# A change to a kernel

A Trainium2 kernel in raw Bass. Each change is traced through the code before it is run; then its result is given, and at the end why.

## The inputs

From the reference program:

~~~python
kernel_name = 'mk_prb_d1_jaxref_r8_0a79ff'
_drawn_inputs = setup_inputs
def setup_inputs(seed: int=0):
    np.random.seed(seed)
    _w = jnp.asarray
    def _L0_attn_setup():
        import jax, jax.numpy as jnp
        import numpy as np
        D_MODEL = 128
        N_HEADS = 16
        D_HEAD = 64
        LAMBDA_INIT = 0.8
        key = jax.random.key(seed)
        ks = jax.random.split(key, 6)
        B, S = (2, 256)
        std = 0.02
        x = jax.random.normal(ks[0], (B, S, D_MODEL), dtype=jnp.float32)
        Wq = jax.random.normal(ks[1], (D_MODEL, 2 * N_HEADS * D_HEAD), dtype=jnp.float32) * std
        Wk = jax.random.normal(ks[2], (D_MODEL, 2 * N_HEADS * D_HEAD), dtype=jnp.float32) * std
        Wv = jax.random.normal(ks[3], (D_MODEL, 2 * N_HEADS * D_HEAD), dtype=jnp.float32) * std
        Wo = jax.random.normal(ks[4], (N_HEADS * D_HEAD, D_MODEL), dtype=jnp.float32) * std
        lq1 = jnp.zeros((D_HEAD,), dtype=jnp.float32)
        lk1 = jnp.zeros((D_HEAD,), dtype=jnp.float32)
        lq2 = jnp.zeros((D_HEAD,), dtype=jnp.float32)
        lk2 = jnp.zeros((D_HEAD,), dtype=jnp.float32)
        return {'x': x, 'Wq': Wq, 'Wk': Wk, 'Wv': Wv, 'Wo': Wo, 'lq1': lq1, 'lk1': lk1, 'lq2': lq2, 'lk2': lk2}
    _L0_attn_in = _L0_attn_setup()
    def _L0_ffn_setup():
        import jax, jax.numpy as jnp
        import numpy as np
        T, Z, D_DIM = (8, 256, 128)
        N_EXP, P_SLOT, H = (64, 32, 128)
        LN_EPS = 1e-05
        key = jax.random.key(seed)
        k = jax.random.split(key, 5)
        s = 0.02
        return {'x': jax.random.normal(k[0], (T, Z, D_DIM), dtype=jnp.float32), 'phi_w': jax.random.normal(k[1], (N_EXP * P_SLOT, D_DIM), dtype=jnp.float32) * s, 'phi_b': jax.random.normal(k[2], (N_EXP * P_SLOT,), dtype=jnp.float32) * s, 'expert_w': jax.random.normal(k[3], (N_EXP, D_DIM, H), dtype=jnp.float32) * s, 'expert_b': jax.random.normal(k[4], (N_EXP, H), dtype=jnp.float32) * s}
    _L0_ffn_in = _L0_ffn_setup()
    _d = {'L0_attn_x': _L0_attn_in['x'], 'L0_attn_Wq': _L0_attn_in['Wq'], 'L0_attn_Wk': _L0_attn_in['Wk'], 'L0_attn_Wv': _L0_attn_in['Wv'], 'L0_attn_Wo': _L0_attn_in['Wo'], 'L0_attn_lq1': _L0_attn_in['lq1'], 'L0_attn_lk1': _L0_attn_in['lk1'], 'L0_attn_lq2': _L0_attn_in['lq2'], 'L0_attn_lk2': _L0_attn_in['lk2'], 'L0_ffn_phi_w': _L0_ffn_in['phi_w'], 'L0_ffn_phi_b': _L0_ffn_in['phi_b'], 'L0_ffn_expert_w': _L0_ffn_in['expert_w'], 'L0_ffn_expert_b': _L0_ffn_in['expert_b']}
    _x0 = _d['L0_attn_x']
    _d['L0_attn_x'] = jax.random.normal(jax.random.fold_in(jax.random.key(seed), 1), (16, 256, 128), dtype=_x0.dtype)
    del _x0
    return _d
def setup_inputs(seed=0):
    import zlib
    import numpy as np
    out = dict(_drawn_inputs(seed))
    spreads = {'L0_attn_lq1': (0.0, 2.0),
     'L0_attn_lk1': (0.0, 2.0),
     'L0_attn_lq2': (0.0, 0.8),
     'L0_attn_lk2': (0.0, 0.8)}
    factors = {'L0_attn_Wq': 8.0,
     'L0_attn_Wk': 8.0,
     'L0_attn_Wv': 8.0,
     'L0_attn_Wo': 8.0,
     'L0_ffn_phi_b': 64.0,
     'L0_ffn_phi_w': 8.0,
     'L0_ffn_expert_w': 8.0,
     'L0_ffn_expert_b': 55.394}
    for name, (base, spread) in spreads.items():
        noise = np.random.default_rng([zlib.crc32(name.encode()), seed]).standard_normal(out[name].shape)
        drawn = base * np.exp(spread * noise) if base else spread * noise
        out[name] = jnp.asarray(drawn.astype(out[name].dtype))
    for name, factor in factors.items():
        out[name] = (out[name] * factor).astype(out[name].dtype)
    return out
~~~

## The kernel

This version passes the check below. Parts that the changes do not touch are left out, as marked.

~~~python
from contextlib import ExitStack
import numpy as np
import concourse.bass as bass
from concourse import mybir
from concourse.alu_op_type import AluOpType as ALU
F32 = mybir.dt.float32
F32R = mybir.dt.float32r
BF16 = mybir.dt.bfloat16
ACT = mybir.ActivationFunctionType
AX = mybir.AxisListType
P = 128
NB, S, D = 16, 256, 128
NT = NB * S
NTT = NT // P
DH = 64
NH = 16
NHH = 2 * NH
G = 4
NG = NHH // G
GV = G * DH
NPAIR = NB // 2
PT = 2 * S
NU = NG * NPAIR
NV = 2 * NU
NE, NP_, NS_ = 64, 32, 2048
NST = NS_ // P
BK = 512
EB = BK // NP_
# ... lines 29 to 34 left out
ITER = NTT
EW = NE // 8
def wait(eng, sem, value):
    if value > 0:
        eng.wait_ge(sem, value)
# ... lines 40 to 49 left out
def load_projections(eng, env, g):
    raw = env["a_raw"][:].rearrange("p (n s r d) -> p n s r d", n=2, s=2, r=2)
    for n, name in enumerate(("wq", "wk")):
# ... lines 53 to 60 left out
def value_halves(env):
    for n, scale in enumerate((OUT_SCALE, env["neg_lam"][:])):
        cols = slice(n * P, (n + 1) * P)
        yield scale, env["v_raw"][:, cols], [w[:, cols] for w in env["v_w"]]
def projections_high(nc, act, env, g):
    act.wait_ge(env["a_raw_in"], 32 * (g + 1))
    nc.scalar.activation(env["a_w"][0][:], env["a_raw"][:], ACT.Copy).then_inc(env["a_hi"], 1)
# ... lines 68 to 75 left out
def values_low(nc, dve, env, g):
    for n, (scale, src, dst) in enumerate(value_halves(env)):
# ... lines 78 to 80 left out
def output_high(nc, act, env, g):
    act.wait_ge(env["wo_raw_in"], 32 * (g + 1))
    nc.scalar.activation(env["wo_w"][0][:], env["wo_raw"][:], ACT.Copy).then_inc(env["wo_hi"], 1)
# ... lines 84 to 87 left out
def setup_phase(nc, env):
    NBANK = 6
    with ExitStack() as ctx:
        def sb(name, shape, dt=F32):
            return ctx.enter_context(nc.sbuf_tensor(name, shape, dt))
        def sem(name):
            return ctx.enter_context(nc.semaphore(name))
        phi_w = sb("phi_w", [P, NST, D])
# ... lines 96 to 100 left out
        stats = sb("stats", [P, NTT, 6])
        mv = sb("mv", [P, NTT, 2])
        var = sb("var", [P, NTT])
        root = sb("root", [P, NTT])
        rstd = sb("rstd", [P, NTT])
        quot = sb("quot", [P, NTT])
        shift = sb("shift", [P, NTT])
        ps = ctx.enter_context(nc.psum_tensor("ps_setup", [P, NBANK, BK], F32))
        x_loaded = [sem(f"x_loaded{c}") for c in range(4)]
        loaded = {n: sem("loaded_" + n) for n in ("phi", "l")}
        s_const = sem("s_const")
        job_done = sem("job_done")
        hi_out = sem("hi_out")
        lo_out = sem("lo_out")
        ln_step = sem("ln_step")
        var_root = sem("var_root")
        xn_dve, xn_act = sem("xn_dve"), sem("xn_act")
        lam_step = sem("lam_step")
        lam_exp = sem("lam_exp")
# ... lines 120 to 122 left out
        QT = NTT // 4
        N_DVE = 5
        jobs = [("phi", i) for i in range(4)] + [("x", i) for i in range(8)]
        def parts(kind, i):
            return [t[:, i * BK:(i + 1) * BK] for t in (phiT if kind == "phi" else xT)]
        block = ctx.enter_context(nc.Block())
        @block.sync
        def _(sp):
# ... lines 131 to 133 left out
            for i, v in enumerate(("lq1", "lk1", "lq2", "lk2")):
# ... lines 135 to 148 left out
        def _(pool):
# ... lines 150 to 157 left out
            nc.gpsimd.memset(env["xt_acc"][:], 0.0)
        @block.scalar
        def _(act):
# ... lines 161 to 165 left out
            def take_hi(n):
                act.wait_ge(job_done, n + 1)
                nc.scalar.activation(parts(*jobs[n])[0], ps[:, n % NBANK, :], ACT.Copy).then_inc(hi_out, 1)
            act.wait_ge(ln_step, 1)
            nc.scalar.activation(root[:], var[:], ACT.Sqrt).then_inc(var_root, 1)
# ... lines 171 to 176 left out
            for t in range(4 * N_DVE, NTT):
                ins = nc.scalar.activation(x_sb[:, t, :], x_sb[:, t, :], ACT.Identity, bias=shift[:, t:t + 1],
                                           scale=rstd[:, t:t + 1])
                if t % 4 == 3:
                    ins.then_inc(xn_act, 1)
# ... lines 182 to 187 left out
        def _(dve):
            for half in range(2):
                tiles = range(half * NTT // 2, (half + 1) * NTT // 2)
                for t in tiles:
                    if t % QT == 0:
                        dve.wait_ge(x_loaded[t // QT], 16)
                    nc.vector.bn_stats(stats[:, t, :], x_sb[:, t, :])
                dve.drain()
                for t in tiles:
                    nc.vector.bn_aggr(mv[:, t, :], stats[:, t, :])
            dve.drain()
            nc.vector.tensor_scalar(var[:], mv[:, :, 1], EPS, None, ALU.add).then_inc(ln_step, 1)
# ... lines 200 to 206 left out
            nc.vector.tensor_tensor(quot[:], quot[:], var[:], ALU.mult).then_inc(ln_step, 1)
# ... lines 208 to 216 left out
            for t in range(4 * N_DVE):
                ins = nc.vector.tensor_scalar(x_sb[:, t, :], x_sb[:, t, :], mv[:, t, 0:1], rstd[:, t:t + 1],
                                              ALU.subtract, ALU.mult)
                if t % 4 == 3:
                    ins.then_inc(xn_dve, 1)
# ... lines 222 to 237 left out
        def _(pe):
            pe.wait_ge(s_const, 4)
            for n, (kind, i) in enumerate(jobs):
# ... lines 241 to 254 left out
def main_phase(nc, env):
    with ExitStack() as ctx:
        def sb(name, shape, dt=F32):
            return ctx.enter_context(nc.sbuf_tensor(name, shape, dt))
        def psum(name, banks):
            return ctx.enter_context(nc.psum_tensor(name, [P, banks, BK], F32))
        def sem(name):
            return ctx.enter_context(nc.semaphore(name))
        o_t = [sb(f"o_t{h}", [P, PT], F32R) for h in range(2)]
        qk = [sb(f"qk{q}", [P, 4, PT]) for q in range(2)]
        v_sb = [sb(f"v_sb{q}", [P, 4, GV]) for q in range(2)]
        e0 = [sb(f"e0{q}", [P, G, P]) for q in range(2)]
        e1 = [sb(f"e1{q}", [P, G, S]) for q in range(2)]
        pT = sb("pT", [P, 3, BK])
        neg_max = sb("neg_max", [P, 2, 2 * G])
        total = sb("total", [P, 2, 2 * G])
        inv = sb("inv", [P, 2, 2 * G])
        fxn = sb("fxn", [P, D])
        logit, disp = env["logit"], env["disp"]
        gmax = sb("gmax", [P, 4, EB])
        dsum = sb("dsum", [P, 4, EB])
        dinv = sb("dinv", [P, 4, EB])
# ... lines 277 to 283 stand in the diff
            sem(n) for n in ("qk_mm", "v_mm", "lg_mm", "xt_mm", "t_mm", "av_mm", "wo_mm"))
        s_mm = [sem(f"s_mm{k}") for k in range(3)]
        odd_half = sem("odd_half")
        qk_dve, qk_act, v_out, lg_out, xt_out, t_out, o_hi, o_lo, wo_out = (
            sem(n) for n in ("qk_dve", "qk_act", "v_out", "lg_out", "xt_out", "t_out", "o_hi", "o_lo", "wo_out"))
        max_done, exp_done, inv_done, norm_done = (sem(n) for n in ("max_done", "exp_done", "inv_done", "norm_done"))
        g_done, d_sub, d_exp, d_sum, d_inv, d_norm = (
# ... lines 291 to 304 stand in the diff
        P_BANK = (0, 1, "t0", "t1")
        V_BANK = (0, 1)
        T_BANK = ("t0", "t1", "s2")
        WO_BANK, LG_BANK = "t0", 0
        c_stored = [[sem(f"c_stored{r}{j}") for j in range(4)] for r in range(2)]
        SB = (1, 2, 0)
        def xt_bank(t, j):
            return j % 2 if t == LAST else 1
        def slot_of(i):
            return 2 * (i % 2) + i // 2
        def bank_of(buf, t, j):
            return buf[:, (t % 2) * NS_ + j * BK:(t % 2) * NS_ + (j + 1) * BK]
        def by_expert(ap):
# ... lines 318 to 321 left out
        xT, phiT, o_acc, xt_acc = env["xT"], env["phiT"], env["o_acc"], env["xt_acc"]
# ... lines 323 to 327 left out
        def run(step):
            for it in range(ITER + 2):
# ... lines 330 to 332 left out
        def _(sp):
            def load_xs(unit, q, pair):
                if not live(unit, NU):
# ... lines 336 to 339 left out
            def load_tile(it):
                if live(it, NTT):
                    wait(sp, xt_mm, 4 * it)
                    wait(sp, lg_mm, 4 * (it + 1))
                if live(it + 1, NTT):
                    for h in range(2):
                        sp.dma_start(f32(fx[h][:]), f32(xT[h][:, (it + 1) * P:(it + 2) * P])).then_inc(fx_in, 16)
                if live(it, NTT):
                    sp.dma_start(fxn[:], x_sb[:, it, :]
                                 ).then_inc(fxn_in, 16)
            def store_weights(t, j):
                if live(t, NTT):
                    sp.wait_ge(c_exp, 4 * t + j + 1)
                    sp.dma_start(c_dram[t, j], bank_of(logit, t, j)).then_inc(c_stored[t % 2][j], 16)
            def iteration(it, kk, g):
                load_xs(2 * it + 2, 0, (2 * kk + 2) % NPAIR)
                store_weights(*back(it, 0, 6))
                store_weights(*back(it, 1, 6))
                if live(g + 1, NG):
# ... lines 359 to 367 left out
                store_weights(*back(it, 2, 6))
                store_weights(*back(it, 3, 6))
                load_tile(it)
            for it in range(ITER - 1):
                iteration(it, it % PER, it // PER)
            for q in range(2):
                sp.wait_ge(xs_in[q], 16 * NU)
            sp.wait_ge(fx_in, 32 * NTT)
            def load_experts(c):
                sp.dma_start(expert_weights(env, EW * c, EW), env["expert_w"][EW * c:EW * (c + 1)].rearrange(
                    "n d h -> d n h")).then_inc(env["ew_in"], 16)
            for c in range(7):
                load_experts(c)
            for n in range(2):
                load_weights(sp, env, n)
            iteration(ITER - 1, (ITER - 1) % PER, (ITER - 1) // PER)
            sp.wait_ge(fxn_in, 16 * NTT)
            load_experts(7)
            sp.wait_ge(xt_mm, 4 * LAST)
            per_tile = env["expert_b"].rearrange("(t r) h -> r t h", r=4)
# ... lines 388 to 395 stand in the diff
        @block.tensor
        def _(pe):
            last_use = {}
            def take_bank(b, by, count):
                if b in last_use:
                    wait(pe, *last_use[b])
                last_use[b] = (by, count)
                return BANKS[b]
            def transposes(v, q, k):
                if k == 0:
                    pe.wait_ge(norm_done, v + 1)
                bank = take_bank(T_BANK[k], t_out, 3 * v + k + 1)
                for i in range(4):
# ... lines 409 to 416 left out
            def scores(v, j, unit):
# ... lines 418 to 421 left out
                def head(i, tile):
                    rows, c0 = slice((i % 2) * DH, (i % 2 + 1) * DH), b * S
                    queries = qk[q][rows, i // 2, c0 + tile * P:c0 + (tile + 1) * P]
                    keys = qk[q][rows, 2 + i // 2, c0:c0 + (tile + 1) * P]
                    if tile == 0:
                        out = ps_s[:, 0, i * P:(i + 1) * P]
                    else:
                        out = ps_s[:, 1 + i % 2, (i // 2) * S:(i // 2 + 1) * S]
# ... lines 430 to 445 left out
            def logits(t, j):
                pe.wait_ge(fx_in, 32 * (t + 1))
                out = take_bank(LG_BANK, lg_out, 4 * t + j + 1)
                product3(pe, out, fx[0][:], fx[1][:], phiT[0][:, j * BK:(j + 1) * BK],
                         phiT[1][:, j * BK:(j + 1) * BK]).then_inc(lg_mm, 1)
            def dispatch(t, j):
# ... lines 452 to 454 left out
                out = take_bank(xt_bank(t, j), xt_out, 4 * t + j + 1)
                pe.matmul(out, fxn[:], bank_of(disp, t, j), start=True, stop=True).then_inc(xt_mm, 1)
            def output(v, j, unit):
# ... lines 458 to 462 left out
                for part in range(3):
                    for i in range(G) if part == 2 else (2 * part, 2 * part + 1):
                        rows, cols = slice((i % 2) * DH, (i % 2 + 1) * DH), slice(i * DH, (i + 1) * DH)
                        if part < 2:
                            mm = pe.matmul(ps_o[rows, 0, b * S:(b + 1) * S], v_sb[q][:, 2 * b, cols],
                                           pT[:, part, (i % 2) * S:(i % 2 + 1) * S],
                                           start=(b == 0 and part == 0), stop=False, skip_group_check=True)
# ... lines 470 to 482 left out
            def make_v(unit, q, g, half, b):
# ... lines 484 to 487 left out
                for i in range(2):
                    w = slice((2 * half + i) * P, (2 * half + i + 1) * P)
                    mm = product3(pe, out[:, i * GV:(i + 1) * GV], xs[q][0][:, w], xs[q][1][:, w], v_w[0][:], v_w[1][:])
                mm.then_inc(v_mm, 1)
            def times_wo(unit, g, b):
                pe.wait_ge(env["wo_hi"], g + 1)
                pe.wait_ge(env["wo_lo"], g + 1)
                pe.wait_ge(o_hi, unit + 1)
                pe.wait_ge(o_lo, unit + 1)
                out = take_bank(b, wo_out, unit + 1)
                product3(pe, out, wo_w[0][:], wo_w[1][:], o_t[0][:], o_t[1][:]).then_inc(wo_mm, 1)
            def step(it, j, g, kk):
                v = 4 * it + j
                unit = 2 * it + j // 2
                if live(v - 2, NV):
                    for k in range(3):
                        transposes(v - 2, j % 2, k)
                if j % 2 == 1:
                    if live(unit + 1, NU):
                        for i in range(G):
                            project(unit + 1, (j // 2 + 1) % 2, g + 1 if (kk, j) == (PER - 1, 3) else g, i, P_BANK[i])
                else:
                    if live(unit, NU):
                        for half in range(2):
                            make_v(unit, (j // 2) % 2, g, half, V_BANK[half])
                    if live(unit - 2, NU) and v != NV + 2:
                        times_wo(unit - 2, g - 1 if kk == 0 else g, WO_BANK)
                if live(v, NV):
                    scores(v, j, unit)
                if v == NV + 1:
                    dispatch(LAST, 1)
                if live(v - 2, NV):
                    output(v - 2, (j + 2) % 4, unit - 1)
                if live(it, NTT):
# ... lines 522 to 546 stand in the diff
                        mm = pe.matmul(free_banks[c][NP_ * r:NP_ * (r + 1), (t % 4) * P:(t % 4 + 1) * P],
                                       xhT[:, t * P + NP_ * r:t * P + NP_ * (r + 1)],
                                       expert_weights(env, e, 1)[:, 0, :], start=True, stop=True,
                                       skip_group_check=True)
                mm.then_inc(y_mm, 1)
        @block.scalar
        def _(act):
            def transposed_out(v, q, k):
                if live(v, NV):
                    act.wait_ge(t_mm, 3 * v + k + 1)
                    wait(act, av_mm, v)
                    nc.scalar.activation(pT[:, k, :], BANKS[T_BANK[k]], ACT.Copy).then_inc(t_out, 1)
            def softmax_exp(v, j):
# ... lines 560 to 563 left out
                for n, k in enumerate(SB):
                    for i in range(G if k == 0 else 2):
# ... lines 566 to 570 left out
                        ins = nc.scalar.activation(dst, dst, ACT.Exp,
                                                   bias=neg_max[:, q, c:c + 1], scale=-1.0, accum_out=total[:, q, c:c + 1])
                    ins.then_inc(exp_done, 1)
            def take_v(unit, j, half):
                if live(unit, NU):
                    act.wait_ge(v_mm, 2 * unit + half + 1)
                    wait(act, av_mm, 2 * (unit - 1))
                    nc.scalar.activation(v_sb[(j // 2) % 2][:, 2 * half:2 * half + 2, :],
                                         BANKS[V_BANK[half]].rearrange("p (t n) -> p t n", t=2),
                                         ACT.Copy).then_inc(v_out, 1)
            def take_keys(unit, q, i, b):
                act.wait_ge(qk_mm, G * unit + i + 1)
                nc.scalar.activation(qk[q][:, i, :], BANKS[b], ACT.Copy).then_inc(qk_act, 1)
            def step(it, j, g, kk):
                v = 4 * it + j
                unit = 2 * it + j // 2
                if j % 2 == 0:
                    if live(unit - 2, NU):
                        act.wait_ge(av_mm, 2 * (unit - 1))
                        wait(act, wo_mm, unit - 2)
                        nc.scalar.activation(o_t[0][:], ps_o[:, 0, :], ACT.Copy).then_inc(o_hi, 1)
# ... lines 592 to 596 left out
                elif live(unit + 1, NU):
# ... lines 598 to 600 left out
                if live(t, NTT):
                    act.wait_ge(c_sub, 4 * t + jj + 1)
                    bank = bank_of(logit, t, jj)
                    nc.scalar.activation(bank, bank, ACT.Exp).then_inc(c_exp, 1)
                t, jj = back(it, j, 1)
                if live(t, NTT):
                    act.wait_ge(d_sub, 4 * t + jj + 1)
                    bank = bank_of(disp, t, jj)
                    nc.scalar.activation(bank, bank, ACT.Exp).then_inc(d_exp, 1)
                if live(v, NV):
                    softmax_exp(v, j)
                if live(g + 1, NG) and (kk, j) == (PER - 1, 1):
                    act.wait_ge(qk_mm, G * NPAIR * (g + 1))
                    projections_high(nc, act, env, g + 1)
                if live(g + 1, NG) and (kk, j) == (PER - 1, 2):
                    act.wait_ge(v_mm, 2 * NPAIR * (g + 1))
                    values_high(nc, act, env, g + 1)
                if live(g, NG) and (kk, j) == (0, 2) and g > 0:
                    act.wait_ge(wo_mm, NPAIR * g)
                    output_high(nc, act, env, g)
# ... lines 621 to 633 stand in the diff
                    nc.scalar.activation(part, part, ACT.Tanh).then_inc(th, 1)
                else:
                    for t in range(4 * c, 4 * c + 4):
# ... lines 637 to 647 stand in the diff
        def _(dve):
            def bank_max(v, j):
                q = j % 2
                for n, k in enumerate(SB):
                    dve.wait_ge(s_mm[k], v + 1)
                    if n == 0:
                        wait(dve, exp_done, 3 * (v - 1))
                    heads, width, here = (G, P, mask[:, P:S]) if k == 0 else (2, S, mask[:])
                    c = 0 if k == 0 else G + 2 * (k - 1)
                    for i in range(heads):
                        part = ps_s[:, k, i * width:(i + 1) * width]
                        dst = e0[q][:, i, :] if k == 0 else e1[q][:, 2 * (k - 1) + i, :]
                        nc.vector.tensor_tensor_reduce(out=dst, in0=part, in1=here, scale=-1.0, scalar=HIGHEST,
# ... lines 661 to 666 left out
            def next_queries(it, j, i):
                unit = 2 * it + j // 2 + 1
                if live(unit, NU):
                    take_queries(unit, (j // 2 + 1) % 2, i, P_BANK[i])
            def take_slots(t, j):
                if live(t, NTT):
                    dve.wait_ge(xt_mm, 4 * t + j + 1)
                    wait(dve, xt_out, 4 * (t - 1) + j + 1)
                    acc = xt_acc[:, j * BK:(j + 1) * BK]
                    nc.vector.tensor_tensor(acc, BANKS[xt_bank(t, j)], acc, ALU.add).then_inc(xt_out, 1)
            def inverse(v, q):
                if live(v, NV):
# ... lines 679 to 681 left out
            def take_logits(t, j):
# ... lines 683 to 685 left out
                if t >= 2:
                    dve.wait_ge(c_bank, 3 * (t - 2) + max(j, 1))
                    dve.wait_ge(c_stored[t % 2][j], 16 * (t // 2))
                nc.vector.tensor_tensor(bank_of(logit, t, j), BANKS[LG_BANK],
                                        bias[:, j * BK:(j + 1) * BK], ALU.add).then_inc(lg_out, 1)
            def group_max(t, j):
# ... lines 692 to 694 left out
                nc.vector.tensor_reduce(gmax[:, j, :], by_expert(bank_of(logit, t, j)), AX.X,
                                        ALU.max).then_inc(g_done, 1)
            def slot_max(t, j):
                if live(t, NTT) and j > 0:
                    wait(dve, m_bank, 3 * t + j - 1)
                    wait(dve, m_done, t)
                    before = bank_of(logit, t, 0) if j == 1 else m_run[:]
                    nc.vector.tensor_tensor(m_run[:], before, bank_of(logit, t, j), ALU.max).then_inc(m_bank, 1)
            def slot_max_end(t):
                if live(t, NTT):
# ... lines 705 to 709 left out
            def dispatch_sum(t, j):
                if live(t, NTT):
                    dve.wait_ge(d_exp, 4 * t + j + 1)
                    nc.vector.tensor_reduce(dsum[:, j, :], by_expert(bank_of(disp, t, j)), AX.X,
                                            ALU.add).then_inc(d_sum, 1)
            def dispatch_inverse(t, j):
                if live(t, NTT):
# ... lines 717 to 720 left out
            def slot_sum(t):
                if live(t, NTT):
                    dve.wait_ge(c_bank, 3 * (t + 1))
                    wait(dve, c_sum, t)
                    nc.vector.tensor_reduce(c_all[:, t * NP_:(t + 1) * NP_],
                                            by_expert(c_run[:]).rearrange("p e s -> p s e"), AX.X,
                                            ALU.add).then_inc(c_sum, 1)
            def slot_inverse(t):
                if live(t, NTT):
                    dve.wait_ge(c_sum, t + 1)
                    part = c_all[:, t * NP_:(t + 1) * NP_]
                    nc.vector.reciprocal(part, part).then_inc(c_inv, 1)
            def take_wo(unit, b):
                dve.wait_ge(wo_mm, unit + 1)
                wait(dve, wo_out, unit)
                o = o_acc[:, (unit % NPAIR) * PT:(unit % NPAIR + 1) * PT]
                nc.vector.tensor_tensor(o, BANKS[b], o, ALU.add).then_inc(wo_out, 1)
            def step(it, j, g, kk):
# ... lines 739 to 741 left out
                if j % 2 == 1:
# ... lines 743 to 747 left out
                    if live(g + 1, NG) and (kk, j) == (PER - 1, 3):
                        values_low(nc, dve, env, g + 1)
                    if live(g, NG) and (kk, j) == (0, 3) and g > 0:
                        output_low(nc, dve, env, g)
                else:
                    if live(unit - 2, NU):
                        dve.wait_ge(o_hi, unit - 1)
                        nc.vector.tensor_tensor(o_t[1][:], ps_o[:, 0, :], f32(o_t[0][:]), ALU.subtract
                                                ).then_inc(o_lo, 1)
                    dispatch_sum(*back(it, j, 2))
                    dispatch_inverse(*back(it, j, 2))
                    slot_max(*back(it, j, 1))
                    if live(unit - 2, NU) and v != NV + 2:
                        take_wo(unit - 2, WO_BANK)
                if live(v, NV):
                    bank_max(v, j)
                if live(g + 1, NG) and (kk, j) == (PER - 1, 2):
                    projections_low(nc, dve, env, g + 1)
# ... lines 766 to 774 stand in the diff
                take_slots(it - 1, j)
                if live(it, NTT):
                    group_max(it, j)
# ... lines 778 to 792 stand in the diff
            dve.drain()
            nc.vector.tensor_scalar(var[:], mv[:, :, 1], EPS, None, ALU.add).then_inc(ln2, 1)
            dve.wait_ge(root_done, 1)
            nc.vector.reciprocal(quot[:], root[:]).then_inc(ln2, 1)
            dve.wait_ge(ln2, 2)
            nc.vector.tensor_tensor(quot[:], quot[:], var[:], ALU.mult).then_inc(ln2, 1)
            dve.wait_ge(ln2, 3)
            nc.vector.tensor_tensor(quot[:], quot[:], root[:], ALU.add).then_inc(ln2, 1)
            dve.wait_ge(ln2, 4)
            nc.vector.tensor_scalar(quot[:], quot[:], 0.5, None, ALU.mult).then_inc(ln2, 1)
            dve.wait_ge(ln2, 5)
            nc.vector.reciprocal(rstd[:], quot[:]).then_inc(ln2, 1)
            dve.wait_ge(ln2, 6)
            nc.vector.scalar_tensor_tensor(out=shift[:], in0=mv[:, :, 0], scalar=-1.0, in1=rstd[:], op0=ALU.mult,
                                           op1=ALU.mult).then_inc(ln2, 1)
            for t in range(NDVE):
                ins = nc.vector.tensor_scalar(xslot[:, t, :], xslot[:, t, :], mv[:, t, 0:1], rstd[:, t:t + 1],
# ... lines 810 to 832 stand in the diff
        def _(pool):
            def step(it, j, g, kk):
                v = 4 * it + j
                t, jj = back(it, j, 1)
                if live(t, NTT):
                    pool.wait_ge(g_done, 4 * t + jj + 1)
                    wait(pool, xt_mm, 4 * (t - 2) + jj + 1)
                    nc.gpsimd.tensor_tensor(by_expert(bank_of(disp, t, jj)), by_expert(bank_of(logit, t, jj)),
                                            gmax[:, jj, :].unsqueeze(2).to_broadcast([P, EB, NP_]),
                                            ALU.subtract).then_inc(d_sub, 1)
                if live(v - 1, NV):
                    q = (j + 1) % 2
                    pool.wait_ge(inv_done, v)
# ... lines 846 to 849 left out
                def add_banks():
                    t, jj = back(it, j, 7)
                    if live(t, LAST) and jj > 0:
                        pool.wait_ge(c_exp, 4 * t + jj + 1)
                        wait(pool, c_bank, 3 * t + jj - 1)
                        wait(pool, c_sum, t)
                        so_far = bank_of(logit, t, 0) if jj == 1 else c_run[:]
                        nc.gpsimd.tensor_tensor(c_run[:], so_far, bank_of(logit, t, jj), ALU.add).then_inc(c_bank, 1)
                if it < ITER:
                    add_banks()
                t, jj = back(it, j, 2)
                if live(t, NTT):
                    pool.wait_ge(d_inv, 4 * t + jj + 1)
                    bank = by_expert(bank_of(disp, t, jj))
                    nc.gpsimd.tensor_tensor(bank, bank, dinv[:, jj, :].unsqueeze(2).to_broadcast([P, EB, NP_]),
                                            ALU.mult).then_inc(d_norm, 1)
                if it >= ITER:
                    add_banks()
                t, jj = back(it, j, 5)
                if live(t, NTT):
                    pool.wait_ge(m_done, t + 1)
                    bank = by_expert(bank_of(logit, t, jj))
# ... lines 872 to 882 stand in the diff
    return place[:, at:at + count * D].rearrange("p (n d) -> p n d", d=D)
def normalise(eng, env, c, i):
    part = env["c_back"][c % len(env["c_back"])][:, i, :].rearrange("p (e s) -> p e s", s=NP_)
    t = 4 * (c // 4) + i
    return eng.tensor_tensor(part, part, env["c_all"][:, t * NP_:(t + 1) * NP_].unsqueeze(1)
                             .to_broadcast([P, EB, NP_]), ALU.mult)
def load_weights(eng, env, n):
    p, j = divmod(n, 4)
    q = n % len(env["c_back"])
    eng.dma_start(env["c_back"][q], env["c_dram"][4 * p:4 * p + 4, j].rearrange("t p n -> p t n")
                  ).then_inc(env["c_back_in"][q], 16)
def combine_phase(nc, env):
    with ExitStack() as ctx:
        def sb(name, shape, dt=F32):
            return ctx.enter_context(nc.sbuf_tensor(name, shape, dt))
        def psum(name, banks):
            return ctx.enter_context(nc.psum_tensor(name, [P, banks, BK], F32))
        def sem(name):
            return ctx.enter_context(nc.semaphore(name))
# ... lines 902 to 904 left out
        NC = NST * NPAIR
        c_hi, c_lo = (sb(n, [P, R, BK], F32R) for n in ("c_hi", "c_lo"))
        fin = sb("fin", [P, PT])
        xres = sb("xres", [P, 2, 4, D])
        res = sb("res", [P, 2, 4, D])
        ps_c, ps_y, ps_f = psum("ps_c", RL), psum("ps_y", 2), psum("ps_f", 1)
        by_dve, ct_mm, c_high, c_low, y_mm, fin_done, f_mm, res_done = (
            sem(n) for n in ("by_dve", "ct_mm", "c_high", "c_low", "y2_mm", "fin_done", "f_mm",
                             "res_done"))
        x_in = [sem("x_in0"), sem("x_in1")]
        stored = [sem("stored0"), sem("stored1")]
        ident, y_t, o_acc = env["ident"], env["y_t"], env["o_acc"]
        c_back, c_back_in, by_pool = env["c_back"], env["c_back_in"], env["by_pool"]
        NB_ = len(c_back)
        x_pair = env["x"].rearrange("(n t p) d -> n p t d", p=P, t=4)
# ... lines 920 to 926 stand in the diff
        @block.sync
        def _(sp):
            def exchange(p):
                if p < NPAIR:
                    wait(sp, res_done, p - 1)
                    sp.dma_start(xres[:, p % 2], x_pair[p]).then_inc(x_in[p % 2], 16)
# ... lines 933 to 940 stand in the diff
                    load_weights(sp, env, n)
                if (n - NB_) % 4 == 2:
                    exchange((n - NB_) // 4)
            exchange(NPAIR)
            for q in range(2):
# ... lines 946 to 952 stand in the diff
                ins.then_inc(by_pool, 1)
        @block.tensor
        def _(pe):
            def untranspose(p):
                pe.wait_ge(fin_done, p + 1)
                wait(pe, res_done, p)
                for i in range(4):
                    mm = pe.transpose(ps_f[:, 0, i * P:(i + 1) * P], fin[:, i * P:(i + 1) * P], ident[:])
                mm.then_inc(f_mm, 1)
            def turn(n):
                c, st = divmod(n, 4)
                if st == 0:
                    pe.wait_ge(by_pool, c + 1)
                    wait(pe, by_dve, shared(c + 1))
                wait(pe, c_low, n - RL + 1)
                for i in range(4):
                    mm = pe.transpose(ps_c[:, n % RL, i * P:(i + 1) * P], c_back[c % NB_][:, i, st * P:(st + 1) * P],
                                      ident[:])
                mm.then_inc(ct_mm, 1)
            def mix(n):
                p, st = divmod(n, NST)
# ... lines 974 to 976 left out
                product3(pe, ps_y[:, p % 2, :], y_t[0][:, st, :], y_t[1][:, st, :], c_hi[:, n % R, :],
                         c_lo[:, n % R, :], start=(st == 0), stop=(st == NST - 1)).then_inc(y_mm, 1)
            for n in range(NC + LAG):
# ... lines 980 to 983 left out
                if n % NST == 8 and n > NST:
                    untranspose(n // NST - 1)
            untranspose(NPAIR - 1)
        @block.scalar
        def _(act):
            for n in range(NC):
                act.wait_ge(ct_mm, n + 1)
                wait(act, y_mm, n - R + 1)
                nc.scalar.activation(c_hi[:, n % R, :], ps_c[:, n % RL, :], ACT.Copy).then_inc(c_high, 1)
        @block.vector
        def _(dve):
# ... lines 995 to 1000 left out
            def finish(p):
                dve.wait_ge(y_mm, NST * (p + 1))
# ... lines 1003 to 1005 left out
            for n in range(NC):
                p, st = divmod(n, NST)
                c = n // 4 + 1
                if n % 4 == 0 and shares(c):
                    dve.wait_ge(c_back_in[c % NB_], 16 * (c // NB_ + 1))
                    normalise(nc.vector, env, c, 3).then_inc(by_dve, 1)
                dve.wait_ge(c_high, n + 1)
                wait(dve, y_mm, n - R + 1)
# ... lines 1014 to 1021 left out
def shared_buffers(nc, ctx, env):
    def sb(name, shape, dt=F32):
        return ctx.enter_context(nc.sbuf_tensor(name, shape, dt))
# ... lines 1025 to 1032 left out
    env["bias"] = sb("bias", [P, NS_])
# ... lines 1034 to 1036 left out
def build(nc, x, wq, wk, wv, wo, lq1, lk1, lq2, lk2, phi_w, phi_b, expert_w, expert_b, out):
    with ExitStack() as ctx:
        def sb(name, shape, dt=F32):
            return ctx.enter_context(nc.sbuf_tensor(name, shape, dt))
        env = dict(x=x.rearrange("b s d -> (b s) d"), wq=wq, wk=wk, wv=wv, wo=wo, lq1=lq1, lk1=lk1, lq2=lq2, lk2=lk2,
                   phi_w=phi_w, phi_b=phi_b, expert_w=expert_w, expert_b=expert_b,
                   out=out.rearrange("b s d -> (b s) d"))
        def sem(name):
            return ctx.enter_context(nc.semaphore(name))
        for name in ("a_raw_in", "v_raw_in", "wo_raw_in", "a_hi", "a_lo", "v_hi", "v_lo", "wo_hi", "wo_lo", "fx_in",
                     "bias_in"):
            env[name] = sem(name)
        env["xs_in"] = [sem("xs_in0"), sem("xs_in1")]
        env["c_dram"] = nc.dram_tensor("c_scratch", [NTT, 4, P, BK], F32, kind="Internal").ap()
        env["ident"] = sb("ident", [P, P])
        xn = env["xn"] = sb("xn", [P, NTT, D])
        xT = env["xT"] = [sb(f"xT{h}", [P, NT], F32R) for h in range(2)]
        phiT = env["phiT"] = [sb(f"phiT{h}", [P, NS_], F32R) for h in range(2)]
        logit = env["logit"] = sb("logit", [P, 2 * NS_])
        disp = env["disp"] = sb("disp", [P, 2 * NS_])
        env["o_acc"] = sb("o_acc", [P, NT])
        env["xt_acc"] = sb("xt_acc", [P, NS_])
        env["c_all"] = sb("c_all", [P, NTT * NP_])
        for name in ("ew_in", "eb_in", "by_pool"):
            env[name] = sem(name)
        env["c_back_in"] = [sem(f"c_back_in{q}") for q in range(4)]
        span = EW * D
        rows = xn[:].rearrange("p t d -> p (t d)")
        env["ew"] = [(f32(xT[h][:]), n * span) for h in range(2) for n in range(2)] + [(rows, n * span) for n in range(4)]
# ... lines 1066 to 1076 stand in the diff
def kernel(**inputs):
    import concourse.bacc as bacc
    from concourse.bass_utils import run_bass_kernel_spmd as run
    nc = bacc.Bacc("TRN2", target_bir_lowering=False, num_devices=1)
    arrays, args = {}, []
    for name in _INS:
        a = np.ascontiguousarray(inputs[name])
        arrays[f"in_{name}"] = a
        args.append(nc.dram_tensor(f"in_{name}", a.shape, mybir.dt.from_np(a.dtype), kind="ExternalInput").ap())
    out = nc.dram_tensor("out_dram", (NB, S, D), F32, kind="ExternalOutput").ap()
    build(nc, *args, out)
    r = run(nc, [arrays], core_ids=[0])
    return r.results[0]["out_dram"]
~~~

## The check

Each version is built for the chip and then run in the instruction-level simulator with its race detector on. The run must end, and the outputs must be finite and agree with the reference within bounds. A version can fail by a data race, a semaphore race, a deadlock, NaN or inf, wrong values, a read of memory that it has not written, or a refusal by the build. The simulator fills memory that was never written with NaN and refuses most reads of bytes that still belong to an earlier tile. The race detector takes semaphore waits and drains, with what follows from them, as order. Queue order serves between TensorE's matmuls and transposes, except in the row-tile case below; on another engine it does not order a compute instruction's write after an earlier compute instruction's read, whatever the distance. It also counts as data races, when nothing orders them, two engines on one PSUM bank and 32-partition quadrant, reads included; two matmuls from different row tiles of one tiling mode into one bank and quadrant; and two Pool instructions in which different Q7 cores both read or both write the same 16 partitions, the cores being counted from each operand's start partition. A wait on an engine's compute instruction covers its earlier compute instructions. Most reads of SBUF or PSUM bytes last written under another tensor's name are refused, padding included.

## Change 1, to the kernel above

~~~diff
--- before.py
+++ after.py
@@ -277,7 +277,7 @@
         m_run = sb("m_run", [P, BK])
         c_run = sb("c_run", [P, BK])
         ps_tu, ps_s, ps_t, ps_o = psum("ps_tu", 2), psum("ps_s", 3), psum("ps_t", 2), psum("ps_o", 1)
-        free_banks = [ps_s[:, 0, :], ps_s[:, 1, :], ps_s[:, 2, :], ps_t[:, 0, :]]
+        free_banks = [ps_s[:, 0, :], ps_s[:, 1, :], ps_s[:, 2, :], ps_t[:, 1, :]]
         xs_in, fx_in, bias_in = env["xs_in"], env["fx_in"], env["bias_in"]
         fxn_in = sem("fxn_in")
         qk_mm, v_mm, lg_mm, xt_mm, t_mm, av_mm, wo_mm = (
@@ -291,14 +291,16 @@
             sem(n) for n in ("g_done", "d_sub", "d_exp", "d_sum", "d_inv", "d_norm"))
         m_bank, m_done, c_sub, c_exp, c_bank, c_sum, c_inv = (
             sem(n) for n in ("m_bank", "m_done", "c_sub", "c_exp", "c_bank", "c_sum", "c_inv"))
-        clip_done, xs_mm, xs_out, ln2, root_done, xhat, th = (
-            sem(n) for n in ("clip_done", "xs_mm", "xs_out", "ln2", "root_done", "xhat", "th"))
+        xs_mm, xs_out, ln2, root_done, xhat, th = (
+            sem(n) for n in ("xs_mm", "xs_out", "ln2", "root_done", "xhat", "th"))
         xh_mm, xh_out, y_mm, y_out, y_hi = (sem(n) for n in ("xh_mm", "xh_out", "y_mm", "y_out", "y_hi"))
         stats = sb("stats2", [P, NST, 6])
         mv = sb("mv2", [P, NST, 2])
         var, root, quot, rstd, shift = (sb(n, [P, NST]) for n in ("var2", "root2", "quot2", "rstd2", "shift2"))
+        warm = sb("warm", [P, 1])
         xslot, xhT = qk[0][:].rearrange("p a (t d) -> p (a t) d", d=D), qk[1][:].rearrange("p a n -> p (a n)")
         NQ = NST // 4
+        QUARTERS = (2, 3, 0, 1)
         NDVE = NST // 2
         LAST = NTT - 1
         BANKS = {0: ps_tu[:, 0, :], 1: ps_tu[:, 1, :], "t0": ps_t[:, 0, :], "t1": ps_t[:, 1, :], "s2": ps_s[:, 2, :]}
@@ -388,8 +390,16 @@
             for r in range(4):
                 sp.dma_start(env["eb"][NP_ * r:NP_ * (r + 1)], per_tile[r].partition_broadcast(NP_)
                              ).then_inc(env["eb_in"], 16)
-            for n in range(4 * NTT - 6, 4 * NTT):
+            sp.wait_ge(xt_mm, 4 * NTT)
+            load_weights(sp, env, 2)
+            for n in range(4 * NTT - 6, 4 * LAST):
                 store_weights(n // 4, n % 4)
+            for j in range(4):
+                sp.wait_ge(c_stored[0][j], 16 * (NTT // 2))
+            sp.wait_ge(c_bank, 3 * LAST)
+            load_weights(sp, env, 3)
+            for j in range(4):
+                store_weights(LAST, j)
             for r in range(2):
                 for j in range(4):
                     sp.wait_ge(c_stored[r][j], 16 * (NTT // 2))
@@ -522,25 +532,24 @@
                     logits(it, j)
                 if live(it - 1, NTT) and v != NV + 1:
                     dispatch(it - 1, j)
-                if v == NV + 3:
-                    times_wo(NU - 1, NG - 1, WO_BANK)
             for i in range(G):
                 project(0, 0, 0, i, i % 2)
             run(step)
             for c in range(NQ):
-                pe.wait_ge(clip_done, c + 1)
+                pe.wait_ge(xt_out, 4 * LAST + c + 1)
                 for t in range(4 * c, 4 * c + 4):
                     mm = pe.transpose(free_banks[c][:, (t % 4) * P:(t % 4 + 1) * P], xt_acc[:, t * P:(t + 1) * P],
                                       ident[:])
                 mm.then_inc(xs_mm, 1)
-            for c in range(NQ):
-                pe.wait_ge(th, c + 1)
+            times_wo(NU - 1, NG - 1, WO_BANK)
+            for n, c in enumerate(QUARTERS):
+                pe.wait_ge(th, n + 1)
                 for t in range(4 * c, 4 * c + 4):
                     mm = pe.transpose(free_banks[c][:, (t % 4) * P:(t % 4 + 1) * P], xslot[:, t, :], ident[:])
                 mm.then_inc(xh_mm, 1)
             pe.wait_ge(env["ew_in"], 16 * (NE // EW))
-            for c in range(NQ):
-                pe.wait_ge(xh_out, c + 1)
+            for n, c in enumerate(QUARTERS):
+                pe.wait_ge(xh_out, n + 1)
                 for t in range(4 * c, 4 * c + 4):
                     for r in range(4):
                         e = 4 * t + r
@@ -621,13 +630,11 @@
             for i in (2, 3):
                 take_keys(0, 0, i, i % 2)
             run(step)
-            for c in range(NQ):
-                act.wait_ge(xs_mm, c + 1)
-                nc.scalar.activation(xslot[:, 4 * c:4 * c + 4, :], free_banks[c], ACT.Copy).then_inc(xs_out, 1)
             act.wait_ge(ln2, 1)
             nc.scalar.activation(root[:], var[:], ACT.Sqrt).then_inc(root_done, 1)
+            nc.scalar.activation(warm[:], var[:, 0:1], ACT.Tanh)
             act.wait_ge(ln2, 7)
-            for c in range(NQ):
+            for c in QUARTERS:
                 part = xslot[:, 4 * c:4 * c + 4, :]
                 if 4 * c < NDVE:
                     act.wait_ge(xhat, c + 1)
@@ -637,11 +644,11 @@
                         ins = nc.scalar.activation(xslot[:, t, :], xslot[:, t, :], ACT.Tanh, bias=shift[:, t:t + 1],
                                                    scale=rstd[:, t:t + 1])
                     ins.then_inc(th, 1)
-            for c in range(NQ):
-                act.wait_ge(xh_mm, c + 1)
+            for n, c in enumerate(QUARTERS):
+                act.wait_ge(xh_mm, n + 1)
                 nc.scalar.activation(xhT[:, c * BK:(c + 1) * BK], free_banks[c], ACT.Copy).then_inc(xh_out, 1)
-            for c in range(NQ):
-                act.wait_ge(y_out, c + 1)
+            for n, c in enumerate(QUARTERS):
+                act.wait_ge(y_out, n + 1)
                 part = slice(4 * c, 4 * c + 4)
                 nc.scalar.activation(env["y_t"][0][:, part, :], env["eb"][:, part, :], ACT.Copy).then_inc(y_hi, 1)
         @block.vector
@@ -766,9 +773,9 @@
                 if j == 0:
                     slot_max_end(it - 1)
                 if j == 3:
-                    if it < ITER + 1:
+                    if it < ITER:
                         slot_sum(it - 2)
-                if j == 0:
+                if j == 0 and it < ITER + 1:
                     slot_inverse(it - 3)
                 if live(it, NTT):
                     take_logits(it, j)
@@ -778,15 +785,16 @@
             for i in range(2):
                 take_queries(0, 0, i, i % 2)
             run(step)
-            take_wo(NU - 1, WO_BANK)
-            for c in range(NQ):
-                dve.wait_ge(xt_out, 4 * LAST + c + 1)
-                part = xt_acc[:, c * BK:(c + 1) * BK]
-                nc.vector.tensor_scalar(part, part, -33000.0, 65000.0, ALU.max, ALU.min).then_inc(clip_done, 1)
-            for t in range(NST):
-                if t % 4 == 0:
-                    dve.wait_ge(xs_out, t // 4 + 1)
-                nc.vector.bn_stats(stats[:, t, :], xslot[:, t, :])
+            for c in range(NQ + 1):
+                if c < NQ:
+                    dve.wait_ge(xs_mm, c + 1)
+                    nc.vector.tensor_scalar(xslot[:, 4 * c:4 * c + 4, :],
+                                            free_banks[c].rearrange("p (t d) -> p t d", t=4), -33000.0, 65000.0,
+                                            ALU.max, ALU.min).then_inc(xs_out, 1)
+                if c > 0:
+                    dve.wait_ge(xs_out, c)
+                    for t in range(4 * c - 4, 4 * c):
+                        nc.vector.bn_stats(stats[:, t, :], xslot[:, t, :])
             dve.drain()
             for t in range(NST):
                 nc.vector.bn_aggr(mv[:, t, :], stats[:, t, :])
@@ -810,23 +818,29 @@
                                               ALU.subtract, ALU.mult)
                 if t % 4 == 3:
                     ins.then_inc(xhat, 1)
+            take_wo(NU - 1, WO_BANK)
+            slot_sum(LAST - 1)
             for j in range(1, 4):
                 dve.wait_ge(c_exp, 4 * LAST + j + 1)
+                dve.wait_ge(c_sum, LAST)
                 wait(dve, c_bank, 3 * LAST + j - 1)
                 so_far = bank_of(logit, LAST, 0) if j == 1 else c_run[:]
                 nc.vector.tensor_tensor(c_run[:], so_far, bank_of(logit, LAST, j), ALU.add).then_inc(c_bank, 1)
+            slot_inverse(LAST - 1)
             slot_sum(LAST)
             dve.wait_ge(env["eb_in"], 64)
             eb, y_t = env["eb"], env["y_t"]
-            for c in range(NQ + 1):
-                if c < NQ:
-                    dve.wait_ge(y_mm, c + 1)
+            for n in range(NQ + 1):
+                if n < NQ:
+                    c = QUARTERS[n]
+                    dve.wait_ge(y_mm, n + 1)
                     part = slice(4 * c, 4 * c + 4)
                     nc.vector.tensor_tensor(eb[:, part, :], free_banks[c].rearrange("p (t h) -> p t h", t=4),
                                             eb[:, part, :], ALU.add).then_inc(y_out, 1)
-                if c > 0:
-                    dve.wait_ge(y_hi, c)
-                    part = slice(4 * c - 4, 4 * c)
+                if n > 0:
+                    c = QUARTERS[n - 1]
+                    dve.wait_ge(y_hi, n)
+                    part = slice(4 * c, 4 * c + 4)
                     nc.vector.tensor_tensor(y_t[1][:, part, :], eb[:, part, :], f32(y_t[0][:, part, :]), ALU.subtract)
             slot_inverse(LAST)
         @block.gpsimd
@@ -872,11 +886,11 @@
                     nc.gpsimd.tensor_tensor(bank, bank, m_all[:, t % 2 * NP_:(t % 2 + 1) * NP_].unsqueeze(1)
                                             .to_broadcast([P, EB, NP_]), ALU.subtract).then_inc(c_sub, 1)
             run(step)
-            for c in range(2):
-                pool.wait_ge(env["c_back_in"][c], 16)
-                for i in range(4):
-                    ins = normalise(nc.gpsimd, env, c, i)
-                ins.then_inc(env["by_pool"], 1)
+            pool.wait_ge(c_bank, 3 * NTT)
+            pool.wait_ge(env["c_back_in"][0], 16)
+            for i in range(4):
+                ins = normalise(nc.gpsimd, env, 0, i)
+            ins.then_inc(env["by_pool"], 1)
 def expert_weights(env, first, count):
     place, at = env["ew"][first // EW]
     at += (first % EW) * D
@@ -920,7 +934,7 @@
         out_pair = env["out"].rearrange("(n t p) d -> n p t d", p=P, t=4)
         NG_ = 4 * NPAIR
         def shares(c):
-            return 2 <= c < NG_ and c % 4 > 0
+            return c < NG_ and c % 4 > 0
         def shared(c):
             return sum(shares(k) for k in range(c))
         block = ctx.enter_context(nc.Block())
@@ -933,8 +947,6 @@
                 if p > 0:
                     sp.wait_ge(res_done, p)
                     sp.dma_start(out_pair[p - 1], res[:, (p - 1) % 2]).then_inc(stored[(p - 1) % 2], 16)
-            for n in range(2, NB_):
-                load_weights(sp, env, n)
             for n in range(NB_, 4 * NPAIR + NB_):
                 if n < 4 * NPAIR:
                     sp.wait_ge(ct_mm, 4 * (n - NB_ + 1))
@@ -946,7 +958,7 @@
                 sp.wait_ge(stored[q], 16 * NPAIR // 2)
         @block.gpsimd
         def _(pool):
-            for c in range(2, NG_):
+            for c in range(1, NG_):
                 pool.wait_ge(c_back_in[c % NB_], 16 * (c // NB_ + 1))
                 for i in range(3 if shares(c) else 4):
                     ins = normalise(nc.gpsimd, env, c, i)
@@ -1066,11 +1078,11 @@
         env["eb"] = disp[:, 0:NS_].rearrange("p (t d) -> p t d", d=D)
         env["y_t"] = [phiT[h][:].rearrange("p (t d) -> p t d", d=D) for h in range(2)]
         env["c_back"] = [f32(xT[h][:, NT // 2:NT]).rearrange("p (t n) -> p t n", t=4) for h in range(2)]
+        env["c_back"] += [buf.rearrange("p (t n) -> p t n", t=4) for buf in (disp[:, NS_:2 * NS_], logit[:, 0:NS_])]
         with ExitStack() as inner:
             shared_buffers(nc, inner, env)
             setup_phase(nc, env)
             main_phase(nc, env)
-        env["c_back"] += [sb(f"c_back{q}", [P, 4, BK])[:] for q in range(2, 4)]
         combine_phase(nc, env)
 _INS = ["L0_attn_x", "L0_attn_Wq", "L0_attn_Wk", "L0_attn_Wv", "L0_attn_Wo", "L0_attn_lq1", "L0_attn_lk1",
         "L0_attn_lq2", "L0_attn_lk2", "L0_ffn_phi_w", "L0_ffn_phi_b", "L0_ffn_expert_w", "L0_ffn_expert_b"]
~~~

### Trace

1. The hunks in order.
- `free_banks[3]`: `ps_t[:, 0]` becomes `ps_t[:, 1]`.
- `clip_done` is dropped; `warm` [P,1] and `QUARTERS = (2, 3, 0, 1)` are added.
- SP tail: waits `xt_mm` 128, loads chunk 2, stores n = 122..123, waits `c_stored[0]` and `c_bank` 93, loads chunk 3, stores tile 31.
- PE tail: the xs transposes wait on `xt_out`; `times_wo(NU - 1)` comes after them; the quarters are reordered.
- ACT tail: the xs copies are removed, a `warm` Tanh is added, the quarters are reordered.
- DVE run: `slot_sum(30)` and `slot_inverse(30)` leave the loop.
- DVE tail: the clip reads PSUM and writes `xslot`; `take_wo`, `slot_sum(30)` and `slot_inverse(30)` are placed later; the quarters are reordered.
- Pool tail: waits `c_bank` 96 and normalises only chunk 0.
- Combine: `shares(1)` becomes true, the loads of 2 and 3 are removed, Pool starts at c = 1.
- `build`: `c_back[2]` is `disp[:, NS_:]`, `c_back[3]` is `logit[:, 0:NS_]`.

2. Is t1 free when quarter 3 is transposed into it? NV = 128. The last T-bank use is `transposes(127, ...)` at step 129. `output(127)` follows on PE and reads `pT[:, 1]`, which ACT writes from t1. Its wait line is left out, but `take_bank(T_BANK[k], t_out, 3 * v + k + 1)` names the release, and PE needs that data. The same reasoning covers s2. Banks `ps_s` 0 and 1 are behind `norm_done` 128, which PE waits on before transposing v = 127; normalising that v comes after its maxima and exps. All four banks are quiet.

3. Does the moved `times_wo(63)` collide? It writes t0, whose last user is transposes(127, 0), recorded with `t_out` 382, and `take_bank` waits for it. `o_hi` and `o_lo` reach 64 at step 130 (unit - 2 = 63 at it = 32, j = 2). t0 is no longer in `free_banks`, so DVE's late `take_wo` reads a bank that PE does not touch again. PE issues this before waiting on `th`, so DVE's `take_wo` wait on `wo_mm` 64 cannot be circular.

4. The clip. PE waits `xt_out` 124 + c + 1; `take_slots(31, c)` increments it at it = 32 in j order, so quarter c is complete. DVE waits `xs_mm` c + 1, then reads `free_banks[c]` as [P,4,128] and writes `xslot` of the same shape. VectorE may read fp32 from PSUM, and this instruction has a single tensor input. `xslot` is `qk[0]`: its ACT and DVE writers precede PE's scores, and those precede `xs_mm`. Clipping after a transpose gives the same values as before it. While DVE reads bank c, PE is on another bank, or on t0.

5. With ACT's copies gone, is `xslot` still ordered? For c = 1..4, `dve.wait_ge(xs_out, c)` stands between clip c-1 and its `bn_stats`. ACT's Tanh follows `ln2` 7, which covers all of the clips and stats. PE's second transposes overwrite the banks after `th`, hence after the DVE reads.

6. `warm` reads `var[:, 0:1]` after `ln2` 1. It is written once and never read, and `var` is not rewritten in this phase. It needs very little space.

7. Quarters. `th` counts 1..4 for quarters 2, 3, 0, 1. NDVE = 8, so quarters 0 and 1 wait `xhat` 1 and 2, and quarters 2 and 3 use ACT's affine form. PE waits `th` n+1, ACT `xh_mm` n+1, PE `xh_out` n+1, DVE `y_mm` n+1, ACT `y_out` n+1, each walking `QUARTERS`. DVE at n = 1 subtracts quarter `QUARTERS[0]` = 2 after `y_hi` 1. The counts match the data.

8. Weight sums. In the run, `slot_sum(it - 2)` with it < 32 ends at tile 29, and `slot_inverse(it - 3)` with it < 33 ends at tile 29 too. Pool's tile 30 adds need `c_sum` 30, which slot_sum(29) gives. The tail's `slot_sum(30)` waits `c_bank` 93 and `c_sum` 30, then raises it to 31. `dve.wait_ge(c_sum, LAST)` stands before DVE overwrites `c_run`, closing the write after read. `c_bank` then goes 94, 95, 96, and slot_sum(31) waits for 96. Pool stops incrementing at 93 through `live(t, LAST)`, so no count is shared between unordered increments.

9. Does the load into `disp[:, NS_:]` hit live data? Tile 31 is odd and lives there. `xt_mm` 128 follows its last matmul; `d_norm`, `d_exp` and the sums precede those matmuls. `eb` is the other half. For `c_dram[0:4, 2]`, DVE's `take_logits` waits `c_stored[t % 2][j]`, and its `lg_out` chain leads to the dispatches and so to `xt_mm`. Stores up to tile 29 are thus known complete.

10. The load into `logit[:, 0:NS_]`, tile 30's half: the remaining stores, n = 122 and 123, are tile 30's j = 2 and 3. `c_stored[0][j]` must reach 16 * 16 = 256, which is the sixteen even tiles 0..30. That finishes the stores' reads and, before them, ACT's exps. `c_bank` 93 finishes Pool's adds. The max readers precede `m_done`, then `c_sub`, then `c_exp`. Slot maxima for tile 31 start from `bank_of(logit, 31, 0)`, the other half.

11. Could SP's early waits deadlock? Tile 31's logits need only tile 29's stores; iteration 31 of SP issues n = 118..121, which includes 29's j = 2 and 3. Nothing that produces `xt_mm` 128 or `c_bank` 93 needs tile 30's late stores, and `eb` loads precede the waits. Pool's `c_bank` 96 comes from DVE, whose path needs PE, ACT and `eb_in`, none of which wait on `by_pool` here.

12. Pool's `c_bank` 96 also follows slot_inverse of tiles 0..3 on DVE, so `normalise(0)` reads finished `c_all` columns.

13. Combine. `len(c_back)` is 4 throughout, so n = 0..3 go to buffers 0..3 with one 16 on each semaphore. `by_pool` is 1 from main, then c + 1. `shared(1)` = 0 and `shared(2)` = 1; DVE at n = 0 normalises c = 1, i = 3, after `c_back_in[1]` 16, while Pool does i = 0..2 of that chunk. `turn` waits for both. Reloads start at n = 4, after `ct_mm` 4. `logit` and `disp` belong to the outer context, and the reads go through the same names.

14. No fault was found. The riskiest access is chunk 3's DMA into tile 30's logits; `sp.wait_ge(c_stored[0][j], 16 * (NTT // 2))` together with `sp.wait_ge(c_bank, 3 * LAST)` closes it. The left-out wait in `output` is a small remaining doubt. The forecast is a pass.

Verdict before the run: it passes the check (chance of passing: 86 in 100).

### Result

The version passed the check. It also gave the right result on a Trainium2 chip.

## Why change 1 passed

A near version failed with a data race:

~~~text
PsumBankConflict: PSUM bank conflict (core 0): DVE READ(ps_t) and the earlier PE WRITE(ps_t) both use PSUM bank 5, partitions 0-31, and nothing orders them: the earlier instruction is PE instruction #5888 and engine DVE is only synchronized with PE instructions through #5885.
Prior Instruction I-9881 :  PE Matmult out=[dt.float32@ps_t_set:[[1024, 128], [1, 512]]] in=[dt.float32r@o_t0_set:[[512, 128], [1, 512]], dt.float32r@wo_w1_set:[[128, 128], [1, 128]]] start_tensor_calc=False stop_tensor_calc=True tile_size=(128, 128) tile_position=(0, 0)  update:S[wo_mm]++1
[cut]
~~~

From that version to this one:

~~~diff
--- before.py
+++ after.py
@@ -278,5 +278,5 @@
         c_run = sb("c_run", [P, BK])
         ps_tu, ps_s, ps_t, ps_o = psum("ps_tu", 2), psum("ps_s", 3), psum("ps_t", 2), psum("ps_o", 1)
-        free_banks = [ps_s[:, 0, :], ps_s[:, 1, :], ps_s[:, 2, :], ps_t[:, 0, :]]
+        free_banks = [ps_s[:, 0, :], ps_s[:, 1, :], ps_s[:, 2, :], ps_t[:, 1, :]]
         xs_in, fx_in, bias_in = env["xs_in"], env["fx_in"], env["bias_in"]
         fxn_in = sem("fxn_in")
~~~

The easiest break was in bank t0. PE now issues `times_wo(NU - 1, NG - 1, WO_BANK)` straight after the four quarters of xs transposes, and `WO_BANK` is "t0". Its `take_bank` waits only on the last recorded user, transposes(127, 0) with `t_out` 382. The xs transposes write `free_banks[c]` without recording anything in `last_use`, so nothing makes PE wait for DVE's clip of quarter 3.

The near version still had `ps_t[:, 0, :]` as `free_banks[3]`. There DVE's clip of quarter 3 waits `xs_mm` 4 and reads bank 5, while PE goes on to the Wo product into that same bank. The message shows a write from `o_t0` and `wo_w1` into `ps_t` with an update of `wo_mm`, and DVE ordered only through PE #5885. The DVE read is likely that clip; the message does not print it.

`ps_t[:, 1, :]` parts the two, so quarter 3 uses t1 and t0 holds only the Wo result until `take_wo(NU - 1, WO_BANK)` reads it after `wo_mm` 64. In the kernel before the change t0 was shared safely: `take_wo` ran on DVE before `clip_done`, and PE's transposes waited for that.

The rule that two engines may not use one PSUM bank and quadrant unordered comes from the message and the Trainium skill's PSUM page.

The trace in hindsight. One detail of step 11 is false: DVE waits `eb_in` only after the adds that raise `c_bank` to 96, so that count does not need `eb_in`; the step's conclusion stands. Step 3 decided it, with step 4: t0 is out of `free_banks`, so while DVE clips a quarter PE is on another bank or on t0. Step 14 named the chunk 3 load as riskiest, whereas the near version broke at t0, which step 3 had closed. Step 2 rested on a left-out wait in `output` for t1's release; the clean run settles that doubt for the simulator's schedule, and the right chip result agrees.

To carry over. When a matmul is moved past transposes that bypass the bank bookkeeping, check that its PSUM bank is none of those whose other-engine readers the matmul does not wait for.
